# A change to a kernel

A Trainium2 kernel in Tile for eight cores. Each change is traced through the code before it is run; then its result is given, and at the end why.

## The inputs

From the reference program:

~~~python
kernel_name = 'mk_seq_postln_d1_jaxref_r8_a663a2'
~~~

The reference program's inputs, by name, type and shape, before any split over the cores:

~~~text
L0_attn_x: bfloat16 [1, 2048, 256]
L0_attn_Wq: bfloat16 [256, 256]
L0_attn_Wkv_down: bfloat16 [256, 64]
L0_attn_Wk_up: bfloat16 [64, 256]
L0_attn_Wv_up: bfloat16 [64, 256]
L0_ffn_gate_w: bfloat16 [16, 256]
L0_ffn_w1: bfloat16 [16, 176, 256]
L0_ffn_w2: bfloat16 [16, 256, 176]
L0_ffn_w3: bfloat16 [16, 176, 256]
L0_ffn_sw1: bfloat16 [352, 256]
L0_ffn_sw2: bfloat16 [256, 352]
L0_ffn_sw3: bfloat16 [352, 256]
~~~

## The kernel

This version passes the check below. Parts that the changes do not touch are left out, as marked.

~~~python
import math
import numpy as np
import ml_dtypes
import concourse.bass as bass
import concourse.tile as tile
from concourse import mybir
BF = mybir.dt.bfloat16
F32 = mybir.dt.float32
FR = mybir.dt.float32r
U32 = mybir.dt.uint32
ACT = mybir.ActivationFunctionType
ALU = mybir.AluOpType
ALL = [list(range(8))]
AXES = ("core_a", "core_b", "hbm")
SHIFT = 80.0
def input_shard_spec():
    return {
        "L0_attn_Wq": (None, AXES),
        "L0_attn_Wk_up": (None, AXES),
        "L0_attn_Wv_up": (None, AXES),
        "L0_ffn_w1": (AXES, None, None),
        "L0_ffn_w2": (AXES, None, None),
        "L0_ffn_w3": (AXES, None, None),
        "L0_ffn_sw1": (AXES, None),
        "L0_ffn_sw2": (None, AXES),
        "L0_ffn_sw3": (AXES, None),
    }
def _rope_table():
    freqs = 1.0 / 10000.0 ** (np.arange(0, 12, 2, dtype=np.float32) / 12)
    emb = np.arange(2048, dtype=np.float32)[:, None] * freqs[None, :].astype(np.float32)
    c, s = np.cos(emb), np.sin(emb)
    t = np.zeros((2048, 32), np.float32)
    t[:, :4] = 1.0
    t[:, 4:16:2] = c
    t[:, 5:16:2] = c
    t[:, 18:24] = -s
    t[:, 26:32] = s
    return np.ascontiguousarray(t.reshape(16, 128, 32).transpose(1, 0, 2))
L_MIN = 1e-25
L_MAX = 1e25
def _selectors():
    e = np.zeros((3, 8, 128), np.int64)
    for r in range(8):
        e[0, r], e[1, r] = r, 8 + r
        e[2, r, 0:48], e[2, r, 48:96], e[2, r, 96:128] = r, 8 + r, 16
    e = e.reshape(-1)
    return (e[None, :] == np.arange(17)[:, None]).astype(ml_dtypes.bfloat16)
def kernel(tc, ins, outs):
# ... lines 49 to 54 left out
    g_dram = [nc.dram_tensor(f"g_dram{i}", [16, n], BF) for i, n in enumerate((128, 64))]
# ... lines 56 to 64 left out
    ):
        xT = cp.tile([128, 2, 2048], BF, name="xT")
        wd = cp.tile([128, 2, 64], BF, name="wd")
        nc.sync.dma_start(out=wd[:], in_=ins["L0_attn_Wkv_down"].rearrange("(h p) l -> p h l", p=128))
        wu = cp.tile([64, 64], BF, name="wu")
        nc.scalar.dma_start(out=wu[:, 0:32], in_=ins["L0_attn_Wk_up"][:, :])
        nc.scalar.dma_start(out=wu[:, 32:64], in_=ins["L0_attn_Wv_up"][:, :])
        wall = cp.tile([128, 2, 96], BF, name="wall")
        wlo = cp.tile([128, 2, 64], BF, name="wlo")
        nc.sync.dma_start_transpose(out=xT[:, :, 0:512], in_=xf[0:512, :])
        nc.scalar.dma_start(out=wall[:, :, 0:32], in_=ins["L0_attn_Wq"].rearrange("(h p) c -> p h c", p=128))
        rope = cp.tile([128, 16, 32], F32, name="rope")
# ... lines 77 to 82 left out
        for nm, snm in (("w1", "sw1"), ("w3", "sw3")):
            t = cp.tile([128, 3, 256], BF, name=nm + "n")
            tl = cp.tile([12, 256], BF, name=nm + "l")
# ... lines 86 to 93 left out
        w2n = cp.tile([128, 2, 396], BF, name="w2n")
# ... lines 95 to 99 left out
        gw = cp.tile([16, 256], BF, name="gw")
        nc.sync.dma_start(out=gw[:], in_=ins["L0_ffn_gate_w"][:, :])
        pid = nc.sync.partition_id()
        xo = [cp.tile([n, 256], BF, name=f"xo{i}") for i, n in enumerate((128, 64, 64))]
# ... lines 104 to 106 left out
        sel = cp.tile([17, 3072], BF, name="sel")
        nc.sync.dma_start(out=sel[:], in_=sel_d[:, :])
        idb = cp.tile([128, 128], BF, name="idb")
        idf = cp.tile([128, 128], F32, name="idf")
        nc.gpsimd.memset(idb[:], 1.0)
        nc.gpsimd.affine_select(idb[:], idb[:], pattern=[[-1, 128]], compare_op=ALU.is_equal, fill=0.0, base=0, channel_multiplier=1)
        qk = cp.tile([128, 16, 4, 64], BF, name="qk")
        nc.gpsimd.memset(qk[:, :, :, 48:64], 0.0)
        nc.gpsimd.memset(qk[:, :, 0:2, 48:49], -SHIFT)
        nc.gpsimd.memset(qk[:, :, 2:4, 48:50], 1.0)
        va = cp.tile([128, 16, 98], FR, name="va")
        vz = cp.tile([128, 49], F32, name="vz")
        nc.gpsimd.memset(vz[:], 0.0)
        nc.gpsimd.memset(vz[:, 16:17], 1.0)
        for h in range(2):
            nc.gpsimd.tensor_copy(va[:, :, 49 * h + 16:49 * h + 49], vz[:, 16:49].unsqueeze(1).broadcast_to([128, 16, 33]))
        nc.gpsimd.tensor_copy(idf[:], idb[:])
        iota = cp.tile([128, 16], F32, name="iota")
        nc.gpsimd.iota(iota[:], pattern=[[1, 16]], base=0, channel_multiplier=0, allow_small_or_imprecise_dtypes=True)
        euler = cp.tile([128, 16], F32, name="euler")
        nc.gpsimd.memset(euler[:], math.e)
        dummy = cp.tile([128, 1], F32, name="dummy")
        mhalf = cp.tile([128, 1], F32, name="mhalf")
        nc.gpsimd.memset(mhalf[:], -0.5)
        gt = cp.tile([17, 64], BF, name="gt")
        gb = [cp.tile([128, 3, 8, n], BF, name=f"gb{i}") for i, n in enumerate((128, 64))]
        for i in range(2):
            nc.gpsimd.memset(gb[i][96:128, 2], 0.5)
        floor = cp.tile([49, 1], F32, name="floor")
        nc.gpsimd.tensor_tensor(floor[:], idf[0:49, 16:17], idf[0:49, 48:49], ALU.add)
        nc.gpsimd.tensor_scalar(floor[:], floor[:], 1e-30, None, ALU.mult)
        okc = cp.tile([128, 3], F32, name="okc")
        nc.gpsimd.memset(okc[:], 0.0)
        ones = cp.tile([128, 16], F32, name="ones")
        nc.gpsimd.memset(ones[:], 1.0)
        wz = cp.tile([128, 512], BF, name="wz")
        nc.vector.memset(wz[:], 0.0)
        def warm(count, cols=512):
            wps = ps_y.tile([128, 512], F32, name="wps", tag="y")
            for _ in range(count):
                nc.tensor.matmul(wps[:, 0:cols], wz[:, 0:128], wz[:, 0:cols], start=True, stop=True)
        def fold_weights():
            warm(5)
            pd = ps_m.tile([64, 256], BF, name="pd", tag="m")
            for h in range(2):
                nc.tensor.transpose(pd[:, 128 * h:128 * h + 128], wd[:, h, :], idb[:])
            warm(3)
            wdT = cp.tile([64, 256], BF, name="wdT")
            nc.vector.tensor_copy(wdT[:], pd[:])
            pf = ps_m.tile([128, 2, 64], F32, name="pf", tag="m")
# ... lines 157 to 161 left out
        pending = []
        def flush():
            todo = pending[:]
            pending.clear()
            for fn in todo:
                fn()
        qT = cp.tile([128, 2048], BF, name="qT")
        kT = cp.tile([128, 2048], BF, name="kT")
        def qkv(j):
            js = slice(4 * j, 4 * j + 4)
            pq = ps_m.tile([128, 4, 96], F32, name="pq", tag="m")
            for i in range(4):
                for h in range(2):
                    xt = xT[:, h, 512 * j + 128 * i:512 * j + 128 * i + 128]
                    nc.tensor.matmul(pq[:, i, :], xt, wall[:, h, :], start=h == 0, stop=False)
                    nc.tensor.matmul(pq[:, i, 32:96], xt, wlo[:, h, :], start=False, stop=h == 1)
            nc.scalar.copy(va[:, js, :].rearrange("p t (h c) -> p t h c", h=2)[:, :, :, 0:16], pq[:, :, 64:96].rearrange("p t (h c) -> p t h c", h=2))
            pending.append(lambda: rotate(j, pq))
        def rotate(j, pq):
            js = slice(4 * j, 4 * j + 4)
            src = pq[:, :, 0:64].rearrange("p t (h c) -> p t h c", h=4)
            a = wp.tile([128, 4, 4, 16], F32, name="ra")
            b = wp.tile([128, 4, 4, 16], F32, name="rb")
# ... lines 185 to 195 left out
        def qk_turn(j):
            pr = ps_m.tile([128, 2, 512], BF, name="pr", tag="m")
            for s in (1, 0):
                for i in range(4):
                    nc.tensor.transpose(pr[:, s, 128 * i:128 * i + 128], qk[:, 4 * j + i, 2 * s:2 * s + 2].rearrange("p h c -> p (h c)"), idb[:])
            def evac():
                nc.vector.tensor_copy(kT[:, 512 * j:512 * j + 512], pr[:, 1, :])
                (nc.scalar.copy if j == 0 else nc.vector.tensor_copy)(qT[:, 512 * j:512 * j + 512], pr[:, 0, :])
            pending.append(evac)
        o_send = [cp.tile([n, 8, 34], F32, name=f"o_send{i}") for i, n in enumerate((128, 64, 64))]
        o_recv = [cp.tile([n, 8, 34], F32, name=f"o_recv{i}") for i, n in enumerate((128, 64, 64))]
        class Block:
            def __init__(self, j):
                self.j = j
                self.groups = [[(4 * j + 1, 0, 384, 128), (4 * j + 3, 384, 128, 384)], [(4 * j + 2, 0, 256, 256)]]
                self.groups += [[(kb, 0, 512, 0)] for kb in range(4 * j, -1, -1)]
                self.count = [0, 0]
                self.total = 2 * (4 * j + 4)
                self.po = None
            def scores(self, g):
                j = self.j
                width = sum(s[2] for s in g)
                s_ps = [ps_s.tile([128, 512], F32, name="s_ps", tag="s") for _ in range(2)]
# ... lines 219 to 227 left out
                for h in range(2):
                    p_sb = ppool.tile([128, 512], FR, name="p_sb", tag="p")
# ... lines 230 to 235 left out
            def values(self, g, ps):
                if self.po is None:
                    self.po = [ps_o.tile([49, 512], F32, name="po", tag="o") for _ in range(2)]
                for kb, off, w, qo in g:
                    for h in range(2):
                        for z in range(2):
                            nc.tensor.matmul(
                                self.po[z][:, qo:512],
                                va[64 * z:64 * z + 64, kb, 17 * h:17 * h + 49],
                                ps[h][64 * z:64 * z + 64, off:off + w],
                                start=self.count[z] == 0, stop=self.count[z] == self.total - 1,
                                tile_position=(64 * z, 0), skip_group_check=True,
                            )
                            self.count[z] += 1
            def evacuate(self):
                self.oa = wp.tile([49, 512], F32, name="oa")
                parts = [slice(0, 256), slice(256, 512)] if self.j == 3 else [slice(0, 512)]
                for c in parts:
                    nc.scalar.activation(self.oa[:, c], self.po[0][:, c], ACT.Identity, bias=floor[:])
                def join(c):
                    nc.vector.tensor_tensor(self.oa[:, c], self.oa[:, c], self.po[1][:, c], ALU.add)
                for c in parts:
                    pending.append(lambda c=c: join(c))
            def turn(self):
                j = self.j
                n = 128 if j < 2 else 64
                m = 512 // n
                ot = ps_m.tile([n, m, 64], F32, name="ot", tag="m")
                for i in range(m):
                    nc.tensor.transpose(ot[:, i, 0:49], self.oa[:, n * i:n * i + n], idf[0:49, 0:49])
                dst = o_send[max(j - 1, 0)][:, (4 * j if j < 2 else 0):(4 * j + 4 if j < 2 else 8), :].rearrange("p s (h c) -> p s h c", h=2)
                src = ot[:].rearrange("p s (h c) -> p s h c", h=2)[:, :, :, 0:17]
                pending.append(lambda: nc.vector.tensor_copy(dst, src))
        def exchange(i):
            with tc.collective(replica_groups=ALL, shared_outs=[o_recv[i][:]], sems=1) as cc:
                (recv,) = cc.sems
                blocks[i + 1].turn()
                flush()
                inc = cc.remote_dma_broadcast_einops(o_recv[i][:], o_send[i][:], remote_sem=recv, rearrange="R p S f -> S p R f")
                cc.wait_inc(recv, inc, acquire=[o_recv[i][:]])
        s13 = cp.tile([128, 2, 2, 396], BF, name="s13")
        s2 = cp.tile([128, 3, 256], BF, name="s2")
        s2l = cp.tile([12, 256], BF, name="s2l")
        w13 = cp.tile([128, 8, 2, 2, 396], BF, name="w13")
        w2T = cp.tile([128, 8, 3, 256], BF, name="w2T")
        w2L = cp.tile([96, 256], BF, name="w2L")
        gT = cp.tile([128, 2, 16], BF, name="gT")
        w13L = cp.tile([128, 2, 2, 8, 12], BF, name="w13L")
        def turn_w13(k):
            t, tl = nat[("w1", "w3")[k]]
            pw = ps_m.tile([128, 2, 512], BF, name="pw", tag="m")
            for h in range(2):
                for c in range(3):
                    nc.tensor.transpose(pw[:, h, 128 * c:128 * c + 128], t[:, c, 128 * h:128 * h + 128], idb[:])
                nc.tensor.transpose(pw[:, h, 384:396], tl[:, 128 * h:128 * h + 128], idb[0:12, 0:12])
            pending.append(lambda: nc.scalar.copy(s13[:, k], pw[:, :, 0:396]))
        def turn_w2():
            pw = ps_m.tile([128, 4, 256], BF, name="pw2", tag="m")
            for h in range(2):
                for c in range(3):
                    nc.tensor.transpose(pw[:, c, 128 * h:128 * h + 128], w2n[:, h, 128 * c:128 * c + 128], idb[:])
                nc.tensor.transpose(pw[0:12, 3, 128 * h:128 * h + 128], w2n[:, h, 384:396], idb[:])
            pending.append(lambda: nc.vector.tensor_copy(s2[:], pw[:, 0:3, :]))
            pending.append(lambda: nc.vector.tensor_copy(s2l[:], pw[0:12, 3, :]))
        def gather_w2():
            pg = ps_m.tile([128, 2, 16], BF, name="pg", tag="m")
            for h in range(2):
                nc.tensor.transpose(pg[:, h, :], gw[:, 128 * h:128 * h + 128], idb[0:16, 0:16])
            nc.vector.tensor_copy(gT[:], pg[:])
            with tc.collective(replica_groups=ALL, shared_outs=[w2T[:], w2L[:]], sems=1) as cc:
                (recv,) = cc.sems
                inc = cc.remote_dma_broadcast_einops(w2T[:].rearrange("p r c d -> p r (c d)"), s2[:].rearrange("p c d -> p (c d)"), remote_sem=recv, repeat="R p f -> S p R f")
                inc += cc.remote_dma_broadcast_einops(w2L[:], s2l[:], remote_sem=recv, repeat="R p f -> S (R p) f")
                cc.wait_inc(recv, inc, acquire=[w2T[:], w2L[:]])
        def gather_w13():
            with tc.collective(replica_groups=ALL, shared_outs=[w13[:]], sems=1) as cc:
                (recv,) = cc.sems
                inc = cc.remote_dma_broadcast_einops(w13[:].rearrange("p r a h c -> p r (a h c)"), s13[:].rearrange("p a h c -> p (a h c)"), remote_sem=recv, repeat="R p f -> S p R f")
                cc.wait_inc(recv, inc, acquire=[w13[:]])
        def leftover_w13():
            nc.gpsimd.tensor_copy(w13L[:], w13[:, :, :, :, 384:396].rearrange("p r k h c -> p k h r c"))
        def layernorm(dst, src, n, later=False):
            st = wp.tile([128, 6], F32, name="st")
            nc.vector.bn_stats(st[0:n], src)
            mv = wp.tile([128, 2], F32, name="mv")
            nc.vector.bn_aggr(mv[0:n], st[0:n])
            ve = wp.tile([128, 1], F32, name="ve")
            nc.vector.tensor_scalar(ve[0:n], mv[0:n, 1:2], 1e-5, None, ALU.add)
            rs = wp.tile([128, 1], F32, name="rs")
            nc.gpsimd.tensor_tensor(rs[0:n], ve[0:n], mhalf[0:n], ALU.pow)
            fin = lambda: nc.vector.tensor_scalar(dst, src, mv[0:n, 0:1], rs[0:n], ALU.subtract, ALU.mult)
            pending.append(fin) if later else fin()
        def w13c(k, c, h):
            return w13[:, c % 8, k, h, 128 * (c // 8):128 * (c // 8) + 128] if c < 24 else w13L[:, k, h].rearrange("p r c -> p (r c)")
        class Piece:
            def __init__(self, i):
                self.i, self.n = i, (128, 64, 64)[i]
                n = self.n
                self.base = (0, 1024, 1536)[i]
                self.x1 = cp.tile([n, 256], F32, name=f"x1_{i}")
                self.xh = cp.tile([128, 2, n], BF, name=f"xh_{i}")
                self.hT = cp.tile([128, 25, n], BF, name=f"hT_{i}")
                self.fs = cp.tile([n, 256], BF, name=f"fs_{i}")
                self.fr = cp.tile([n, 8, 256], BF, name=f"fr_{i}")
                self.y = None
            def norm(self):
                n, i = self.n, self.i
                o = o_recv[i][:].rearrange("p r (h c) -> p r h c", h=2)
                xr = wp.tile([n, 256], F32, name=f"xr{i}", bufs=1)
                rl = wp.tile([n, 8, 2, 1], F32, name=f"rl{i}", bufs=1)
                nc.vector.reciprocal(rl[:], o[:, :, :, 16:17])
                nc.vector.tensor_tensor(xr[:].rearrange("p (r h c) -> p r h c", r=8, h=2), o[:, :, :, 0:16], rl[:].broadcast_to([n, 8, 2, 16]), ALU.mult)
                nc.vector.tensor_tensor(xr[:], xr[:], xo[i][:], ALU.add)
                layernorm(self.x1[:], xr[:], n, True)
            def count(self):
                n, i = self.n, self.i
                l = o_recv[i][:].rearrange("p r (h c) -> p (r h) c", h=2)[:, :, 16]
                ge = wp.tile([n, 16], F32, name="ge", bufs=1)
                nc.vector.tensor_scalar(ge[:], l, L_MIN, None, ALU.is_ge)
                nc.vector.scalar_tensor_tensor(ge[:], l, L_MAX, ge[:], ALU.is_le, ALU.mult, accum_out=okc[0:n, i:i + 1])
            def turn(self):
                n = self.n
                px = ps_m.tile([128, 2, 128], F32, name="px", tag="m")
                for h in range(2):
                    nc.tensor.transpose(px[:, h, 0:n], self.x1[:, 128 * h:128 * h + 128], idf[0:n, 0:n])
                self.xl = wp.tile([128, 2, n], BF, name=f"xl{self.i}", bufs=1)
                def evac():
                    nc.vector.tensor_copy(self.xh[:], px[:, :, 0:n])
                    nc.vector.tensor_tensor(self.xl[:], px[:, :, 0:n], self.xh[:], ALU.subtract)
                pending.append(evac)
            def gate(self):
                n, i = self.n, self.i
                pl = ps_m.tile([n, 16], F32, name="pl", tag="m")
                k = 0
                for t in (self.xh, self.xl):
                    for h in range(2):
                        nc.tensor.matmul(pl[:], t[:, h, :], gT[:, h, :], start=k == 0, stop=k == 3)
                        k += 1
                pending.append(lambda: self.pick(pl))
            def pick(self, pl):
                n, i = self.n, self.i
                lg = wp.tile([n, 16], F32, name=f"lg{i}", bufs=1)
                nc.vector.tensor_copy(lg[:], pl[:])
                m8 = wp.tile([n, 8], F32, name=f"m8{i}", bufs=1)
                self.eg = wp.tile([n, 16], F32, name=f"eg{i}", bufs=1)
                i8 = wp.tile([n, 8], U32, name=f"i8{i}", bufs=1)
                nc.vector.max(m8[:], lg[:])
                nc.vector.tensor_scalar(self.eg[:], lg[:], m8[:, 0:1], None, ALU.subtract)
                nc.gpsimd.tensor_tensor(self.eg[:], euler[0:n], self.eg[:], ALU.pow)
                nc.vector.max_index(i8[:], m8[:], lg[:])
                fi = wp.tile([n, 2], F32, name=f"fi{i}", bufs=1)
                nc.vector.tensor_copy(fi[:], i8[:, 0:2])
                self.mk = wp.tile([n, 16], F32, name=f"mk{i}", bufs=1)
                nc.vector.tensor_scalar(self.mk[:], iota[0:n], fi[:, 0:1], None, ALU.is_equal)
                nc.vector.scalar_tensor_tensor(self.mk[:], iota[0:n], fi[:, 1:2], self.mk[:], ALU.is_equal, ALU.add)
            def gates(self):
                n, i = self.n, self.i
                se = wp.tile([n, 1], F32, name=f"se{i}", bufs=1)
                nc.vector.tensor_reduce(se[:], self.eg[:], mybir.AxisListType.X, ALU.add)
                re = wp.tile([n, 1], F32, name=f"re{i}", bufs=1)
                nc.vector.reciprocal(re[:], se[:])
                nc.vector.tensor_scalar(self.mk[:], self.mk[:], re[:], 0.5, ALU.mult, ALU.mult)
                self.g = wp.tile([n, 17], BF, name=f"g{i}", bufs=1)
                nc.vector.memset(self.g[:, 16:17], 0.5)
                nc.vector.tensor_tensor(self.g[:, 0:16].rearrange("p (w r) -> p r w", w=2), self.eg[:].rearrange("p (r w) -> p r w", w=2), self.mk[:].rearrange("p (r w) -> p r w", w=2), ALU.mult)
            def gate_turn(self):
                n, i = self.n, self.i
                pgt = ps_m.tile([17, n], BF, name="pgt", tag="m")
                nc.tensor.transpose(pgt[:], self.g[:], idb[0:n, 0:n])
                pending.append(lambda: nc.vector.tensor_copy(gt[:], pgt[:]) if i == 2 else self.spread(pgt))
            def spread(self, pgt):
                n, i = self.n, self.i
                gs = wp.tile([16, n], BF, name=f"gs{i}", bufs=1)
                nc.vector.tensor_copy(gs[:], pgt[0:16, :])
                nc.sync.dma_start(out=g_dram[i][:, :], in_=gs[:])
                gd = g_dram[i][:, :].rearrange("(w r) t -> w r t", w=2)
                nc.sync.dma_start(out=gb[i][:, 0:2], in_=gd.unsqueeze(0).broadcast_to([128, 2, 8, n]))
                for w in range(2):
                    nc.sync.dma_start(out=gb[i][48 * w:48 * w + 48, 2], in_=gd[w].unsqueeze(0).broadcast_to([48, 8, n]))
            def spread_pe(self, z):
                n = self.n
                pg = ps_s.tile([128, 8, n], F32, name="pgb", tag="s")
                for c in range(8):
                    nc.tensor.matmul(pg[:, c, :], sel[:, 128 * (8 * z + c):128 * (8 * z + c) + 128], gt[:], start=True, stop=True)
                hT = self.hT[:, 8 * z:8 * z + 8, :]
                pending.append(lambda: nc.vector.tensor_tensor(hT, hT, pg[:], ALU.mult))
            def up(self, cs, tail, u3_m=False):
                n, i = self.n, self.i
                per = (512 if tail else 256) // n
                m = 96 if cs[0] == 24 else 128
                nn = len(cs)
                if tail:
                    u1 = ps_s.tile([128, per, n], F32, name="u1", tag="s")[0:m, 0:nn]
                    u3 = ps_m.tile([128, per, n], F32, name="u3", tag="m") if u3_m else ps_o.tile([128, per, n], F32, name="u3", tag="o")
                    u3 = u3[0:m, 0:nn]
                else:
                    u = ps_m.tile([128, 2, per, n], F32, name="u", tag="m")
                    u1, u3 = u[0:m, 0, 0:nn], u[0:m, 1, 0:nn]
                for k, u in ((0, u1), (1, u3)):
                    for c in cs:
                        for h in range(2):
                            nc.tensor.matmul(u[:, c - cs[0], :], w13c(k, c, h), self.xh[:, h, :], start=h == 0, stop=h == 1)
                hT = self.hT[0:m, cs[0]:cs[0] + nn, :]
                th = wp.tile([128, per, n], BF, name=f"th{tail}{i}", bufs=3 if tail else 2)[0:m, 0:nn]
                nc.scalar.activation(th, u1, ACT.Silu if tail else ACT.Tanh, scale=1.0 if tail else 0.5)
                def combine():
                    if not tail:
                        uu = wp.tile([128, per, n], BF, name=f"uu{i}", bufs=2)
                        nc.vector.scalar_tensor_tensor(uu[:], th, 1.0, u1, ALU.add, ALU.mult)
                        nc.vector.tensor_tensor(hT, uu[:], u3, ALU.mult)
                    elif m == 128:
                        nc.vector.scalar_tensor_tensor(hT, u3, 2.0, th, ALU.mult, ALU.mult)
                    else:
                        nc.vector.tensor_tensor(hT, th, u3, ALU.mult)
                pending.append(combine)
            def weigh(self, z, pool=False):
                sl = slice(8 * z, 8 * z + 8)
                g = gb[self.i][:, z]
                hT = self.hT[:, sl, :]
                (nc.gpsimd if pool else nc.vector).tensor_tensor(hT, hT, g, ALU.mult)
            def down(self, z):
                n, i = self.n, self.i
                if self.y is None:
                    self.left = 25
                    shape = [128, 256] if n == 128 else [128, 2, n]
                    self.y = ps_y.tile(shape, F32, name="y", tag="y")
                for c in (range(8 * z, 8 * z + 8) if z < 3 else [24]):
                    hT = self.hT[:, c, :] if c < 24 else self.hT[0:96, c, :]
                    start, stop = self.left == 25, self.left == 1
                    self.left -= 1
                    w2 = w2T[:, c % 8, c // 8, :] if c < 24 else w2L[:]
                    if n == 128:
                        nc.tensor.matmul(self.y[:], hT, w2, start=start, stop=stop)
                    else:
                        for h in range(2):
                            nc.tensor.matmul(self.y[:, h, :], w2[:, 128 * h:128 * h + 128], hT, start=start and h == 0, stop=stop and h == 1, skip_group_check=True)
            def close(self):
                n, i = self.n, self.i
                y = self.y
                if n == 64:
                    ys = wp.tile([128, 2, n], F32, name=f"ys{i}", bufs=1)
                    nc.scalar.copy(ys[:], y[:])
                    y = ps_m.tile([n, 256], F32, name="yt", tag="m")
                    for h in range(2):
                        nc.tensor.transpose(y[:, 128 * h:128 * h + 128], ys[:, h, :], idf[:])
                x2 = wp.tile([n, 256], F32, name=f"x2{i}", bufs=1)
                nc.vector.tensor_tensor(x2[:], self.x1[:], y[:], ALU.add)
                layernorm(self.fs[:], x2[:], n)
            def publish(self, close=True):
                n, i = self.n, self.i
                with tc.collective(replica_groups=ALL, shared_outs=[self.fr[:]], sems=1) as cc:
                    (recv,) = cc.sems
                    if close:
                        self.close()
                        flush()
                    inc = cc.remote_dma_broadcast_einops(self.fr[:], self.fs[:], remote_sem=recv, repeat="R p f -> S p R f")
                    cc.wait_inc(recv, inc, acquire=[self.fr[:]])
                nc.sync.dma_start(out=out[self.base:self.base + 8 * n, :].rearrange("(r p) d -> p r d", r=8), in_=self.fr[:])
        cnt_s = cp.tile([16, 3], F32, name="cnt_s")
        cnt_r = cp.tile([16, 8, 3], F32, name="cnt_r")
        flag_f = cp.tile([16, 1], F32, name="flag_f")
        flag = cp.tile([16, 1], mybir.dt.int32, name="flag")
        def tally():
            pc = ps_m.tile([16, 3], F32, name="pc", tag="m")
            nc.tensor.matmul(pc[:], ones[:], okc[:], start=True, stop=True)
            pending.append(lambda: nc.vector.tensor_copy(cnt_s[:], pc[:]))
        def share_tally():
            with tc.collective(replica_groups=ALL, shared_outs=[cnt_r[:]], sems=1) as cc:
                (recv,) = cc.sems
                inc = cc.remote_dma_broadcast_einops(cnt_r[:], cnt_s[:], remote_sem=recv, repeat="R p f -> S p R f")
                cc.wait_inc(recv, inc, acquire=[cnt_r[:]])
        def judge():
            nc.vector.tensor_reduce(flag_f[:], cnt_r[:].rearrange("p r f -> p (r f)"), mybir.AxisListType.X, ALU.add)
            nc.vector.tensor_scalar(flag[:], flag_f[:], 32767.5, None, ALU.is_lt)
        def true_max(j):
            for t in range(4 * j, 4 * j + 4):
                for h in range(2):
                    top = wp.tile([128, 4], F32, name="top")
                    keys = 128 * (t + 1)
                    nch = (keys + 511) // 512
                    for z in range(nch):
                        w = min(512, keys - 512 * z)
                        sp = ps_s.tile([128, 512], F32, name="sp", tag="s")
                        nc.tensor.matmul(
                            sp[:, 0:w], qT[64 * h:64 * h + 48, 128 * t:128 * t + 128], kT[64 * h:64 * h + 48, 512 * z:512 * z + w],
                            start=True, stop=True, tile_position=(64 * h, 0),
                        )
                        ss = ppool.tile([128, 512], F32, name="ss", tag="p")
# ... lines 524 to 528 left out
                    m = wp.tile([128, 1], F32, name="m")
                    nc.vector.tensor_reduce(m[:], top[:, 0:nch], mybir.AxisListType.X, ALU.max)
                    nc.vector.tensor_scalar(m[:], m[:], -1.0, None, ALU.mult)
                    nc.vector.tensor_copy(qk[:, t, h, 48:49], m[:])
                    nc.vector.tensor_tensor(qk[:, t, h, 49:50], m[:], qk[:, t, h, 48:49], ALU.subtract)
        def start_again():
            for j in range(4):
                true_max(j)
                qk_turn(j)
                flush()
            for j in range(4):
                blocks[j] = bl = Block(j)
                for g in bl.groups:
                    bl.values(g, bl.scores(g))
                bl.evacuate()
                flush()
                if j == 0:
                    bl.turn()
                    flush()
                else:
                    exchange(j - 1)
            for p in P:
                p.y = None
                p.norm()
                flush()
                p.turn()
                flush()
                p.gate()
                flush()
                p.gates()
                p.gate_turn()
                flush()
                per = 512 // p.n
                for c in list(range(0, 24, per)) + [24]:
                    p.up(list(range(c, c + per)) if c < 24 else [24], True)
                    flush()
                for z in range(3):
                    if p.i < 2:
                        p.weigh(z)
                    else:
                        p.spread_pe(z)
                    flush()
                    p.down(z)
                p.down(3)
                p.publish()
                flush()
        P = [Piece(i) for i in range(3)]
        blocks = [Block(j) for j in range(4)]
        steps = [(bl, g) for bl in blocks for g in bl.groups]
        last = {}
        for n, (bl, g) in enumerate(steps):
            last[bl.j] = n
        first, second = {}, {}
        def a(step, fn, *args):
            first.setdefault(step, []).append((fn, args))
        def b(step, fn, *args):
            second.setdefault(step, []).append((fn, args))
        e1, e2 = last[1] + 1, last[2] + 1
        a(1, qk_turn, 1)
        a(1, qkv, 2)
# ... lines 589 to 591 left out
        a(4, gather_w13)
        a(4, blocks[0].turn)
        a(5, qk_turn, 2)
        a(7, qk_turn, 3)
        a(e1, turn_w2)
        a(e1, warm, 2)
        a(e1 + 1, exchange, 0)
        a(e1 + 2, gather_w2)
        a(e1 + 5, P[0].norm)
        a(e1 + 8, P[0].turn)
        a(e1 + 9, P[0].gate)
        a(e2, P[0].up, [0, 1], False)
        b(e2, P[0].up, [2, 3], False)
        a(e2 + 1, exchange, 1)
        a(e2 + 1, P[0].gates)
        a(e2 + 3, leftover_w13)
        a(e2 + 3, P[0].gate_turn)
        a(e2 + 4, P[0].up, [4, 5], False)
        a(e2 + 5, P[1].norm)
        a(e2 + 6, P[0].up, [6, 7], False)
        a(e2 + 8, P[1].turn)
        a(e2 + 9, P[1].gate)
        a(e2 + 10, P[0].weigh, 0)
        a(e2 + 10, P[0].up, [8, 9], False)
        a(e2 + 11, P[1].gates)
        a(e2 + 12, P[0].count)
        a(e2 + 12, P[1].count)
        a(e2 + 12, P[0].up, [10, 11], False)
        a(e2 + 13, P[1].gate_turn)
        a(e2 + 14, P[0].down, 0)
        def do(fn, *a):
            flush()
            fn(*a)
        fold_weights()
        do(qkv, 0)
        do(qkv, 1)
        rot1 = pending.pop()
        warm(12, 256)
        do(qk_turn, 0)
        warm(8, 256)
        flush()
        pending.append(rot1)
        LOOK = 3
        ready = {}
        for n in range(LOOK):
            ready[n] = steps[n][0].scores(steps[n][1])
        for n, (bl, g) in enumerate(steps):
            flush()
            for fn, args in first.get(n, []):
                do(fn, *args)
            while len(ready) + n < len(steps) and len(ready) <= (2 if steps[n + len(ready)][0].j == 1 else LOOK):
                m = n + len(ready)
                ready[m] = steps[m][0].scores(steps[m][1])
            flush()
            for fn, args in second.get(n, []):
                do(fn, *args)
            bl.values(g, ready.pop(n))
            if n == last[bl.j]:
                bl.evacuate()
        flush()
        o, q, p = P
        nc.scalar.activation(dummy[:], mhalf[:], ACT.Silu)
        o.up([12, 13, 14, 15], True, True)
        hold = pending.pop()
        do(exchange, 2)
        hold()
        do(o.up, [16, 17, 18, 19], True)
        do(o.weigh, 1)
        do(o.up, [20, 21, 22, 23], True)
        do(q.up, list(range(0, 8)), True)
        do(o.weigh, 2, True)
        do(q.weigh, 0, True)
        do(o.down, 1)
        do(p.norm)
        do(q.up, list(range(8, 16)), True)
        do(o.up, [24], True)
        do(o.down, 2)
        do(o.down, 3)
        hold = pending[:]
        pending.clear()
        do(p.turn)
        flush()
        pending.extend(hold)
        do(p.gate)
        do(p.count)
        do(q.weigh, 1, True)
        do(q.up, list(range(16, 24)), True)
        do(p.up, list(range(0, 8)), True)
        do(tally)
        do(q.up, [24], True)
        do(q.weigh, 2, True)
        do(share_tally)
        do(o.publish)
        do(p.up, list(range(8, 16)), True)
        do(p.gates)
        do(q.down, 0)
        do(q.down, 1)
        do(q.down, 3)
        do(q.down, 2)
        do(p.gate_turn)
        do(p.up, list(range(16, 24)), True)
        do(q.publish)
        do(p.up, [24], True)
        do(p.spread_pe, 0)
        do(p.spread_pe, 1)
        do(p.spread_pe, 2)
        do(judge)
        do(p.down, 3)
        for z in range(3):
            do(p.down, z)
        do(p.publish)
        bad = nc.values_load(flag[0:1, 0:1], skip_runtime_bounds_check_because="only compared with zero")
        with tc.If(bad > 0):
            start_again()
~~~

## The check

Each version is built for the chip and then run in the instruction-level simulator with its race detector on. The run must end, and the outputs must be finite and agree with the reference within bounds. A version can fail by a data race, a semaphore race, a deadlock, NaN or inf, wrong values, a read of memory that it has not written, or a refusal by the build. The simulator fills memory that was never written with NaN and refuses most reads of bytes that still belong to an earlier tile. Tile gives a tile its slot at its first write; tiles of one tag take their slots in the order in which the code first writes them, while other ready work may be reordered; a deadlock over slots is found when the kernel is built.

## Change 1, to the kernel above

~~~diff
--- before.py
+++ after.py
@@ -1,4 +1,3 @@
-import math
 import numpy as np
 import ml_dtypes
 import concourse.bass as bass
@@ -123,8 +122,6 @@
         nc.gpsimd.tensor_copy(idf[:], idb[:])
         iota = cp.tile([128, 16], F32, name="iota")
         nc.gpsimd.iota(iota[:], pattern=[[1, 16]], base=0, channel_multiplier=0, allow_small_or_imprecise_dtypes=True)
-        euler = cp.tile([128, 16], F32, name="euler")
-        nc.gpsimd.memset(euler[:], math.e)
         dummy = cp.tile([128, 1], F32, name="dummy")
         mhalf = cp.tile([128, 1], F32, name="mhalf")
         nc.gpsimd.memset(mhalf[:], -0.5)
@@ -337,6 +334,7 @@
                 self.hT = cp.tile([128, 25, n], BF, name=f"hT_{i}")
                 self.fs = cp.tile([n, 256], BF, name=f"fs_{i}")
                 self.fr = cp.tile([n, 8, 256], BF, name=f"fr_{i}")
+                self.xl = cp.tile([128, 2, n], BF, name=f"xl_{i}")
                 self.y = None
             def norm(self):
                 n, i = self.n, self.i
@@ -358,7 +356,6 @@
                 px = ps_m.tile([128, 2, 128], F32, name="px", tag="m")
                 for h in range(2):
                     nc.tensor.transpose(px[:, h, 0:n], self.x1[:, 128 * h:128 * h + 128], idf[0:n, 0:n])
-                self.xl = wp.tile([128, 2, n], BF, name=f"xl{self.i}", bufs=1)
                 def evac():
                     nc.vector.tensor_copy(self.xh[:], px[:, :, 0:n])
                     nc.vector.tensor_tensor(self.xl[:], px[:, :, 0:n], self.xh[:], ALU.subtract)
@@ -371,29 +368,34 @@
                     for h in range(2):
                         nc.tensor.matmul(pl[:], t[:, h, :], gT[:, h, :], start=k == 0, stop=k == 3)
                         k += 1
-                pending.append(lambda: self.pick(pl))
+                pending.extend(self.pick(pl))
             def pick(self, pl):
                 n, i = self.n, self.i
+                m8 = wp.tile([n, 8], F32, name=f"m8{i}", bufs=1)
+                self.nm = wp.tile([n, 1], F32, name=f"nm{i}", bufs=1)
+                self.eg = wp.tile([n, 16], F32, name=f"eg{i}", bufs=1)
+                self.se = wp.tile([n, 1], F32, name=f"se{i}", bufs=1)
+                self.mk = wp.tile([n, 16], F32, name=f"mk{i}", bufs=1)
+                i8 = wp.tile([n, 8], U32, name=f"i8{i}", bufs=1)
+                fi = wp.tile([n, 2], F32, name=f"fi{i}", bufs=1)
                 lg = wp.tile([n, 16], F32, name=f"lg{i}", bufs=1)
-                nc.vector.tensor_copy(lg[:], pl[:])
-                m8 = wp.tile([n, 8], F32, name=f"m8{i}", bufs=1)
-                self.eg = wp.tile([n, 16], F32, name=f"eg{i}", bufs=1)
-                i8 = wp.tile([n, 8], U32, name=f"i8{i}", bufs=1)
-                nc.vector.max(m8[:], lg[:])
-                nc.vector.tensor_scalar(self.eg[:], lg[:], m8[:, 0:1], None, ALU.subtract)
-                nc.gpsimd.tensor_tensor(self.eg[:], euler[0:n], self.eg[:], ALU.pow)
-                nc.vector.max_index(i8[:], m8[:], lg[:])
-                fi = wp.tile([n, 2], F32, name=f"fi{i}", bufs=1)
-                nc.vector.tensor_copy(fi[:], i8[:, 0:2])
-                self.mk = wp.tile([n, 16], F32, name=f"mk{i}", bufs=1)
-                nc.vector.tensor_scalar(self.mk[:], iota[0:n], fi[:, 0:1], None, ALU.is_equal)
-                nc.vector.scalar_tensor_tensor(self.mk[:], iota[0:n], fi[:, 1:2], self.mk[:], ALU.is_equal, ALU.add)
+                self.lg = lg
+                mk = self.mk
+                return [
+                    lambda: nc.vector.tensor_copy(lg[:], pl[:]),
+                    lambda: nc.vector.max(m8[:], lg[:]),
+                    lambda: nc.vector.tensor_scalar(self.nm[:], m8[:, 0:1], -1.0, None, ALU.mult),
+                    lambda: nc.vector.max_index(i8[:], m8[:], lg[:]),
+                    lambda: nc.vector.tensor_copy(fi[:], i8[:, 0:2]),
+                    lambda: nc.vector.tensor_scalar(mk[:], iota[0:n], fi[:, 0:1], None, ALU.is_equal),
+                    lambda: nc.vector.scalar_tensor_tensor(mk[:], iota[0:n], fi[:, 1:2], mk[:], ALU.is_equal, ALU.add),
+                ]
+            def gate_exp(self):
+                nc.scalar.activation(self.eg[:], self.lg[:], ACT.Exp, bias=self.nm[:], accum_out=self.se[:])
             def gates(self):
                 n, i = self.n, self.i
-                se = wp.tile([n, 1], F32, name=f"se{i}", bufs=1)
-                nc.vector.tensor_reduce(se[:], self.eg[:], mybir.AxisListType.X, ALU.add)
                 re = wp.tile([n, 1], F32, name=f"re{i}", bufs=1)
-                nc.vector.reciprocal(re[:], se[:])
+                nc.vector.reciprocal(re[:], self.se[:])
                 nc.vector.tensor_scalar(self.mk[:], self.mk[:], re[:], 0.5, ALU.mult, ALU.mult)
                 self.g = wp.tile([n, 17], BF, name=f"g{i}", bufs=1)
                 nc.vector.memset(self.g[:, 16:17], 0.5)
@@ -418,12 +420,15 @@
                 for c in range(8):
                     nc.tensor.matmul(pg[:, c, :], sel[:, 128 * (8 * z + c):128 * (8 * z + c) + 128], gt[:], start=True, stop=True)
                 hT = self.hT[:, 8 * z:8 * z + 8, :]
-                pending.append(lambda: nc.vector.tensor_tensor(hT, hT, pg[:], ALU.mult))
-            def up(self, cs, tail, u3_m=False):
+                gs = wp.tile([128, 8, n], BF, name="gsp", bufs=2)
+                nc.scalar.copy(gs[:], pg[:])
+                pending.append(lambda: nc.vector.tensor_tensor(hT, hT, gs[:], ALU.mult))
+            def up(self, cs, tail, u3_m=False, copy=False, tanh=False):
                 n, i = self.n, self.i
                 per = (512 if tail else 256) // n
                 m = 96 if cs[0] == 24 else 128
                 nn = len(cs)
+                tanh = tanh or not tail
                 if tail:
                     u1 = ps_s.tile([128, per, n], F32, name="u1", tag="s")[0:m, 0:nn]
                     u3 = ps_m.tile([128, per, n], F32, name="u3", tag="m") if u3_m else ps_o.tile([128, per, n], F32, name="u3", tag="o")
@@ -437,16 +442,21 @@
                             nc.tensor.matmul(u[:, c - cs[0], :], w13c(k, c, h), self.xh[:, h, :], start=h == 0, stop=h == 1)
                 hT = self.hT[0:m, cs[0]:cs[0] + nn, :]
                 th = wp.tile([128, per, n], BF, name=f"th{tail}{i}", bufs=3 if tail else 2)[0:m, 0:nn]
-                nc.scalar.activation(th, u1, ACT.Silu if tail else ACT.Tanh, scale=1.0 if tail else 0.5)
+                nc.scalar.activation(th, u1, ACT.Tanh if tanh else ACT.Silu, scale=0.5 if tanh else 1.0)
+                gain = 2.0 if m == 128 and not tanh else 0.5 if m == 96 and tanh else 1.0
+                if copy:
+                    t3 = wp.tile([128, per, n], BF, name=f"t3{i}", bufs=2)[0:m, 0:nn]
+                    nc.scalar.activation(t3, u3, ACT.Copy, scale=gain)
+                    u3, gain = t3, 1.0
                 def combine():
-                    if not tail:
-                        uu = wp.tile([128, per, n], BF, name=f"uu{i}", bufs=2)
-                        nc.vector.scalar_tensor_tensor(uu[:], th, 1.0, u1, ALU.add, ALU.mult)
-                        nc.vector.tensor_tensor(hT, uu[:], u3, ALU.mult)
-                    elif m == 128:
-                        nc.vector.scalar_tensor_tensor(hT, u3, 2.0, th, ALU.mult, ALU.mult)
+                    uu = th
+                    if tanh:
+                        uu = wp.tile([128, per, n], BF, name=f"uu{tail}{i}", bufs=2)[0:m, 0:nn]
+                        nc.vector.scalar_tensor_tensor(uu, th, 1.0, u1, ALU.add, ALU.mult)
+                    if gain == 1.0:
+                        nc.vector.tensor_tensor(hT, uu, u3, ALU.mult)
                     else:
-                        nc.vector.tensor_tensor(hT, th, u3, ALU.mult)
+                        nc.vector.scalar_tensor_tensor(hT, u3, gain, uu, ALU.mult, ALU.mult)
                 pending.append(combine)
             def weigh(self, z, pool=False):
                 sl = slice(8 * z, 8 * z + 8)
@@ -456,39 +466,41 @@
             def down(self, z):
                 n, i = self.n, self.i
                 if self.y is None:
-                    self.left = 25
+                    self.left = 29
                     shape = [128, 256] if n == 128 else [128, 2, n]
                     self.y = ps_y.tile(shape, F32, name="y", tag="y")
+                def go(a, b, col, width):
+                    start, stop = self.left == 29, self.left == 1
+                    if n == 128:
+                        nc.tensor.matmul(self.y[:, col:col + width], a, b, start=start, stop=stop, skip_group_check=True)
+                    else:
+                        for h in range(col // 128, (col + width) // 128):
+                            nc.tensor.matmul(self.y[:, h, :], b[:, 128 * h - col:128 * h - col + 128], a, start=start and h == 0, stop=stop and h == 1, skip_group_check=True)
+                    self.left -= 1
                 for c in (range(8 * z, 8 * z + 8) if z < 3 else [24]):
                     hT = self.hT[:, c, :] if c < 24 else self.hT[0:96, c, :]
-                    start, stop = self.left == 25, self.left == 1
-                    self.left -= 1
-                    w2 = w2T[:, c % 8, c // 8, :] if c < 24 else w2L[:]
-                    if n == 128:
-                        nc.tensor.matmul(self.y[:], hT, w2, start=start, stop=stop)
-                    else:
-                        for h in range(2):
-                            nc.tensor.matmul(self.y[:, h, :], w2[:, 128 * h:128 * h + 128], hT, start=start and h == 0, stop=stop and h == 1, skip_group_check=True)
+                    go(hT, w2T[:, c % 8, c // 8, :] if c < 24 else w2L[:], 0, 256)
+                    if c == 0:
+                        for t in (self.xh, self.xl):
+                            for h in range(2):
+                                go(t[:, h, :], idb[:], 128 * h, 128)
+            def flip(self):
+                ys = wp.tile(list(self.y.shape), F32, name=f"ys{self.i}", bufs=1)
+                nc.scalar.copy(ys[:], self.y[:])
+                self.y = ys
+                if self.n == 64:
+                    self.y = ps_m.tile([64, 256], F32, name="yt", tag="m")
+                    for h in range(2):
+                        nc.tensor.transpose(self.y[:, 128 * h:128 * h + 128], ys[:, h, :], idf[:])
             def close(self):
-                n, i = self.n, self.i
-                y = self.y
-                if n == 64:
-                    ys = wp.tile([128, 2, n], F32, name=f"ys{i}", bufs=1)
-                    nc.scalar.copy(ys[:], y[:])
-                    y = ps_m.tile([n, 256], F32, name="yt", tag="m")
-                    for h in range(2):
-                        nc.tensor.transpose(y[:, 128 * h:128 * h + 128], ys[:, h, :], idf[:])
-                x2 = wp.tile([n, 256], F32, name=f"x2{i}", bufs=1)
-                nc.vector.tensor_tensor(x2[:], self.x1[:], y[:], ALU.add)
-                layernorm(self.fs[:], x2[:], n)
+                layernorm(self.fs[:], self.y[:], self.n)
             def publish(self, close=True):
                 n, i = self.n, self.i
                 with tc.collective(replica_groups=ALL, shared_outs=[self.fr[:]], sems=1) as cc:
                     (recv,) = cc.sems
                     if close:
                         self.close()
-                        flush()
-                    inc = cc.remote_dma_broadcast_einops(self.fr[:], self.fs[:], remote_sem=recv, repeat="R p f -> S p R f")
+                        inc = cc.remote_dma_broadcast_einops(self.fr[:], self.fs[:], remote_sem=recv, repeat="R p f -> S p R f")
                     cc.wait_inc(recv, inc, acquire=[self.fr[:]])
                 nc.sync.dma_start(out=out[self.base:self.base + 8 * n, :].rearrange("(r p) d -> p r d", r=8), in_=self.fr[:])
         cnt_s = cp.tile([16, 3], F32, name="cnt_s")
@@ -555,6 +567,7 @@
                 flush()
                 p.gate()
                 flush()
+                p.gate_exp()
                 p.gates()
                 p.gate_turn()
                 flush()
@@ -570,6 +583,7 @@
                     flush()
                     p.down(z)
                 p.down(3)
+                p.flip()
                 p.publish()
                 flush()
         P = [Piece(i) for i in range(3)]
@@ -603,9 +617,10 @@
         a(e2, P[0].up, [0, 1], False)
         b(e2, P[0].up, [2, 3], False)
         a(e2 + 1, exchange, 1)
-        a(e2 + 1, P[0].gates)
+        a(e2 + 2, P[0].gate_exp)
+        a(e2 + 3, P[0].gates)
         a(e2 + 3, leftover_w13)
-        a(e2 + 3, P[0].gate_turn)
+        a(e2 + 4, P[0].gate_turn)
         a(e2 + 4, P[0].up, [4, 5], False)
         a(e2 + 5, P[1].norm)
         a(e2 + 6, P[0].up, [6, 7], False)
@@ -613,7 +628,8 @@
         a(e2 + 9, P[1].gate)
         a(e2 + 10, P[0].weigh, 0)
         a(e2 + 10, P[0].up, [8, 9], False)
-        a(e2 + 11, P[1].gates)
+        a(e2 + 11, P[1].gate_exp)
+        a(e2 + 12, P[1].gates)
         a(e2 + 12, P[0].count)
         a(e2 + 12, P[1].count)
         a(e2 + 12, P[0].up, [10, 11], False)
@@ -647,59 +663,80 @@
                 do(fn, *args)
             bl.values(g, ready.pop(n))
             if n == last[bl.j]:
+                if bl.j == 3:
+                    nc.scalar.activation(dummy[:], mhalf[:], ACT.Silu)
                 bl.evacuate()
         flush()
         o, q, p = P
-        nc.scalar.activation(dummy[:], mhalf[:], ACT.Silu)
-        o.up([12, 13, 14, 15], True, True)
-        hold = pending.pop()
-        do(exchange, 2)
-        hold()
-        do(o.up, [16, 17, 18, 19], True)
-        do(o.weigh, 1)
-        do(o.up, [20, 21, 22, 23], True)
-        do(q.up, list(range(0, 8)), True)
-        do(o.weigh, 2, True)
-        do(q.weigh, 0, True)
-        do(o.down, 1)
-        do(p.norm)
-        do(q.up, list(range(8, 16)), True)
-        do(o.up, [24], True)
-        do(o.down, 2)
-        do(o.down, 3)
-        hold = pending[:]
-        pending.clear()
-        do(p.turn)
-        flush()
-        pending.extend(hold)
-        do(p.gate)
-        do(p.count)
-        do(q.weigh, 1, True)
-        do(q.up, list(range(16, 24)), True)
-        do(p.up, list(range(0, 8)), True)
-        do(tally)
-        do(q.up, [24], True)
-        do(q.weigh, 2, True)
-        do(share_tally)
-        do(o.publish)
-        do(p.up, list(range(8, 16)), True)
-        do(p.gates)
-        do(q.down, 0)
-        do(q.down, 1)
-        do(q.down, 3)
-        do(q.down, 2)
-        do(p.gate_turn)
-        do(p.up, list(range(16, 24)), True)
-        do(q.publish)
-        do(p.up, [24], True)
-        do(p.spread_pe, 0)
-        do(p.spread_pe, 1)
-        do(p.spread_pe, 2)
-        do(judge)
-        do(p.down, 3)
+        def take(fn, *a, **k):
+            at = len(pending)
+            fn(*a, **k)
+            new = pending[at:]
+            del pending[at:]
+            return new
+        def run(*lists):
+            lists = [list(x) for x in lists]
+            while any(lists):
+                for x in lists:
+                    if x:
+                        x.pop(0)()
+        def eighth(c):
+            return list(range(8 * c, 8 * c + 8))
+        o12 = take(o.up, [12, 13, 14, 15], True, u3_m=True)
+        exchange(2)
+        run(o12)
+        o16 = take(o.up, [16, 17, 18, 19], True)
+        o20 = take(o.up, [20, 21, 22, 23], True)
+        run(o16)
+        o.weigh(1)
+        q0 = take(q.up, eighth(0), True)
+        o24 = take(o.up, [24], True, u3_m=True)
+        run(o20)
+        o.weigh(2)
+        q8 = take(q.up, eighth(1), True, copy=True)
+        run(o24, q0)
+        o.down(1)
+        o.down(2)
+        fin = take(p.norm)
+        run(q8, fin)
+        o.down(3)
+        o.flip()
+        run(take(p.turn))
+        q24 = take(q.up, [24], True, u3_m=True)
+        q16 = take(q.up, eighth(2), True, copy=True)
+        nc.scalar.activation(dummy[:], mhalf[:], ACT.Exp)
+        pk = take(p.gate)
+        run(pk, [p.count, lambda: q.weigh(0)] + q16 + [lambda: q.weigh(1), lambda: q.weigh(2)])
+        run(q24)
+        p.gate_exp()
+        p0 = take(p.up, eighth(0), True, tanh=True, copy=True)
+        q.down(0)
+        q.down(1)
+        p8 = take(p.up, eighth(1), True, tanh=True, copy=True)
+        q.down(3)
+        q.down(2)
+        run(take(tally))
+        share_tally()
+        p.gates()
+        run(p0)
+        o.publish()
+        p24 = take(p.up, [24], True, u3_m=True, tanh=True, copy=True)
+        p16 = take(p.up, eighth(2), True, tanh=True, copy=True)
+        run(take(p.gate_turn))
+        run(p8, p24)
+        s0 = take(p.spread_pe, 0)
+        s8 = take(p.spread_pe, 1)
+        run(p16, s0, s8)
+        q.flip()
+        q.publish()
+        s16 = take(p.spread_pe, 2)
+        p.down(3)
+        run(s16)
         for z in range(3):
-            do(p.down, z)
-        do(p.publish)
+            p.down(z)
+        p.flip()
+        judge()
+        p.publish()
         bad = nc.values_load(flag[0:1, 0:1], skip_runtime_bounds_check_because="only compared with zero")
         with tc.If(bad > 0):
             start_again()
~~~

### Trace

1. Hunks in order.
- `import math`, `euler`: removed.
- `Piece.__init__`: `self.xl` becomes a `cp` tile; `turn` no longer allocates it.
- `gate`/`pick`: `pick` returns seven lambdas. `gate_exp` is new (ScalarE Exp with `bias=self.nm`, `accum_out=self.se`). `gates` loses its reduce.
- `spread_pe`: copies `pg` to `gsp` (wp, bufs=2).
- `up`: adds `copy` and `tanh`, tags `t3{i}` and `uu{tail}{i}`, and a `gain`.
- `down`: 29 steps instead of 25, with x1 added through `idb`. `flip` is split from `close`, and `x2` is gone.
- `publish`: the inner `flush()` is gone.
- `start_again`: calls `gate_exp` and `flip`.
- Schedule: steps shift by one or two, and the tail is rewritten with `take`/`run`.

2. Removed names. The printed uses of `euler` and `math` are the deleted ones. About 5 KiB of wp is added for `t3` at i=1,2 plus 2 KiB each for `uuTrue2` and `gsp` and 1 KiB for `ys0`, while three 1 KiB `x2` tiles leave. The total cannot be formed from the printed lines.

3. Step numbers. `range(4 * j, -1, -1)` has 4j+1 entries, so the groups number 3, 7, 11 and 15, 36 in all. `last` is 2, 9, 20, 35, so e1=10 and e2=21. `P[0].gate` is at 19, `gate_exp` at 23, `gates` at 24, `gate_turn` at 25, `weigh` 0 at 31 and `down` 0 at 35. `P[1].gate` is at 30, `gate_exp` at 32, `gates` at 33, `gate_turn` at 34. All fall at or below 35, so none is lost.

4. Is `nm` written before Exp reads it? `pending.extend(self.pick(pl))` queues the writers, and `do` flushes before each call, so piece 0 writes `nm`, `lg` and `mk` before step 23. For `p`, `run(pk, ...)` empties all seven before `p.gate_exp()`. In `start_again` a `flush()` stands between. `se` is written by `accum_out` before `reciprocal(re[:], self.se[:])`. The Trainium skill gives ACTIVATE an accumulator output that sums fp32 results along the free dim, and a per-partition bias. exp(l − max) equals the old e to the power (l − max).

5. `down` counts. Piece 0: `down(0)` makes 8 + 4 = 12 steps, `down(1)` 8, `down(2)` 8, `down(3)` 1: 29. Piece 1 in order 0,1,3,2 and piece 2 in order 3,0,1,2 also give 29. First trip for `o`: left=29, c=0, start on all 256 columns. Then the identity terms with start false add `t.T @ I` into columns 128h..128h+127: tokens by features, the right orientation. Last trip: left=1, stop.

6. n=64: y is [128,2,64], 512 bytes, one bank. First trip: h=0 starts and clears the bank's bits; h=1 finds clear bits and overwrites. That is the Trainium skill's PSUM rule for `first_mm`. For the identity with col=128, `range(1, 2)` gives h=1 and `b[:, 0:128]`, so `idb.T @ t` is the h=1 half. For `p` the start falls at c=24, which writes both halves, and c=0 comes later. Correct.

7. Who writes `xl`? `evac` writes `self.xh` and `self.xl` in `turn`: piece 0 after step 18, piece 1 after 29, `p` in `run(take(p.turn))`. All precede their `down`. xh+xl keeps about 16 bits of x1, close enough to the dropped fp32 add.

8. Gains. Silu with m=128 gives 2, halved by the 0.5 in the gates. Tanh gives (tanh(u/2)+1)·u = 2·silu, gain 1. For m=96, silu takes 1 and tanh takes 0.5. With `copy`, the gain goes into `t3` and becomes 1.0. The non-tail call yields `uu * u3` as before. Each VectorE instruction has at most one PSUM tensor: `u1` or `u3`, never both. ScalarE may read PSUM. Both gates of `pg` are selected bf16 values, so the bf16 `gs` is exact.

9. Tail, piece `o`. `run(o12)` precedes `o.weigh(1)` (chunks 8–15). `run(o16)` and `run(o20)` precede `o.weigh(2)` (16–23). `run(o24, q0)` precedes `o.down(3)`. `exchange(2)` flushes only the turn copy, since `take` removed `o12`.

10. Piece `q`. The second list of the long `run` is count, weigh 0, q16, weigh 1, weigh 2; q0 and q8 ran earlier. `run(q24)` precedes `q.down(3)`. Ordered.

11. Piece `p`. `run(p0)`, then `run(p8, p24)`, then `run(p16, s0, s8)`: each combine comes before its multiply, p0 before s0, p8 before s8. `run(s16)` follows p16 and precedes `p.down(2)`. `gt` is copied by `run(take(p.gate_turn))` before `spread_pe`. `p.count` precedes `tally`, and `share_tally` precedes `judge`.

12. Could slots deadlock? With tanh, `u1` is held until its combine. Tag s order: p0, p8, p24, p16, then three `pg`. The pool depths are in left-out lines; suppose two. p24 waits for p0's combine, already written. p16 waits for p8's combine, which comes later in the code, but it needs only p8's `th`, `u1`, `t3` and a `uu` slot. `uuTrue2` goes in order p0, p8, p24, p16 with immediate readers. `pg` 1 waits for p16's combine, which needs no `pg`. No cycle arises, because other ready work may move ahead.

13. `t3` for i=2 with two slots: p0, p8, p24, p16. p16's slot comes from p8's combine, which does not need p16's `t3`. `thTrue2` has three: p16 waits for p0. `gsp`: the third comes after s0. Tag o: p0 and p8 free `u3` at the ScalarE copy. Tag m holds `q24`'s u3 while `pl` is used; the q24 combine does not need `pl`. Tag y: `o.flip` reads y before `q.down`, and `q.flip` before `p.down`. Closed.

14. `publish` without `flush()`: `close` calls `layernorm` with later=False, so `fin()` runs at once and `fs` is written before the broadcast. `self.y` is then `ys` (o) or the PSUM `yt` (q, p), each one source of [n,256]. bn_stats and tensor_scalar on VectorE may read fp32 PSUM. Each collective keeps its own `wait_inc` and acquire, and `inc` is always set as `close=True`.

15. `start_again`: resets `p.y = None`, uses defaults (silu, no copy), and `flip` precedes `publish`. `xl` is rewritten by its `turn` there.

16. Weighing. The riskiest new access is the held tanh `u1` of p8 across the slot request of p16. Residual doubt lies in unseen pool sizes and in builder rules for Copy with a scale. The forecast is a pass.

Verdict before the run: it passes the check (chance of passing: 82 in 100).

### Result

The version passed the check.

## Why change 1 passed

A near version deadlocked:

~~~text
concourse.bass_interp.DeadlockException: Deadlock detected!
Tile y_1550 (needed by I-1551, InstMatmult from kernel.py::478) is waiting for a slot of tag 'y' (without tag= or offset=, a tile's tag is its name) of pool 'ps_y' (bufs=1); all of that tag's slots are held by y_1213.
If the tiles on a line above must be live at the same time, raise bufs= for their tag or give some of them another tag.
Core 0, ins I-1552, InstMatmult from kernel.py::478 deadlocked waiting for instruction I-1551, InstMatmult from kernel.py::478 to start in instruction I-1552
[cut]
~~~

From that version to this one:

~~~diff
--- before.py
+++ after.py
@@ -486,12 +486,12 @@
                                 go(t[:, h, :], idb[:], 128 * h, 128)
             def flip(self):
+                ys = wp.tile(list(self.y.shape), F32, name=f"ys{self.i}", bufs=1)
+                nc.scalar.copy(ys[:], self.y[:])
+                self.y = ys
                 if self.n == 64:
-                    ys = wp.tile([128, 2, 64], F32, name=f"ys{self.i}", bufs=1)
-                    nc.scalar.copy(ys[:], self.y[:])
                     self.y = ps_m.tile([64, 256], F32, name="yt", tag="m")
                     for h in range(2):
                         nc.tensor.transpose(self.y[:, 128 * h:128 * h + 128], ys[:, h, :], idf[:])
             def close(self):
-                self.flip()
                 layernorm(self.fs[:], self.y[:], self.n)
             def publish(self, close=True):
@@ -584,4 +584,5 @@
                     p.down(z)
                 p.down(3)
+                p.flip()
                 p.publish()
                 flush()
@@ -700,4 +701,5 @@
         run(q8, fin)
         o.down(3)
+        o.flip()
         run(take(p.turn))
         q24 = take(q.up, [24], True, u3_m=True)
@@ -726,4 +728,5 @@
         s8 = take(p.spread_pe, 1)
         run(p16, s0, s8)
+        q.flip()
         q.publish()
         s16 = take(p.spread_pe, 2)
@@ -732,4 +735,5 @@
         for z in range(3):
             p.down(z)
+        p.flip()
         judge()
         p.publish()
~~~

The version holds because piece `o` gives up its PSUM accumulator before piece `q` asks for one. The message gives `ps_y` `bufs=1`, so the `y` tiles of the three pieces take one slot in turn. In the tail, `q.down(0)` and `q.down(1)` stand well before `o.publish()`. The added `o.flip()` directly after `o.down(3)` runs `nc.scalar.copy(ys[:], self.y[:])` and then `self.y = ys`, so the later `layernorm(self.fs[:], self.y[:], self.n)` reads SBUF, and the last PSUM access stands before `q.down(0)`.

In the near version `flip` was called from `close` and did nothing for n = 128. The normalization inside `o.publish()` still read the PSUM tile, after `q`'s matmuls in code order. The message shows a matmul needing `y_1550` while `y_1213` held the only slot. By the hunk headers line 478 is the matmul of the n = 64 branch of `go`, so `y_1550` belongs to `q` or `p`; of these only `q` asks for the slot before the earlier piece's last read in code order, so the tiles are `q`'s and `o`'s. Why that later read did not run first is cut off. The wait in `share_tally` does not explain it, because `cc.wait_inc` by default executes nothing and holds no engine; a likely link is `tally`, whose matmul is written after the blocked ones and whose VectorE copy is written before the read.

The older kernel was protected by `do(o.publish)` before `do(q.down, 0)`. The message gives the single slot of tag `y` and its holder; that a slot is freed only after every access to its tile is Tile's rule.

On a chip. No chip run of this version is shown, and a pass in the simulator leaves that open.

The trace in hindsight. The forecast was right. Step 13 decided it: "Tag y: `o.flip` reads y before `q.down`" is exact, and `q.flip()` likewise precedes `p.down(3)`. Step 2 is false at "About 5 KiB of wp is added for `t3` at i=1,2": a `t3` tile is 8 × 64 × 2 = 1024 bytes, two slots each for two pieces, so 4 KiB. Step 12 rested on left-out pool depths and took "other ready work may move ahead", which the check only allows, for a promise; the near version shows that a reader written later need not free its slot in time. Step 16 named the `u1` tile as the riskiest access, while the near version broke at `y`. The pass settles the doubts about pool sizes and Copy with a scale for the builder and simulator only.

To carry over. When a tail is reordered so that one piece's accumulation starts before an earlier piece's closing normalization, check for a single-slot PSUM tag that every read of the earlier tile, including one inside a later publish, is written before the next tile's first matmul.
